# A change to a kernel

A Trainium2 kernel in raw Bass. Each change is traced through the code before it is run; then its result is given, and at the end why.

## The kernel

This version passes the check below. Parts that the changes do not touch are left out, as marked.

~~~python
from contextlib import ExitStack
import concourse.bass as bass
from concourse import mybir
F32 = mybir.dt.float32
BF16 = mybir.dt.bfloat16
I32 = mybir.dt.int32
ALU = mybir.AluOpType
ACT = mybir.ActivationFunctionType
AX = mybir.AxisListType.X
B, T, D = 16, 256, 256
P = 128
C = D // P
TT = T // P
H = 16
DH = D // H
HC = P // DH
RANK = 8
M = 20
MP = 24
NL = 11
MLP = 4 * D
EPS = 1e-5
# ... lines 23 to 52 stand in the diff
_at = 0
for _name, _n in (("self", C * D), ("gq", 2 * C * D), ("gk", 2 * C * D), ("gv", C * 2 * D),
                  ("q2", C * D), ("k2", C * D), ("v2", C * D), ("o2", C * D),
                  ("w1", C * MLP), ("w2", MLP // P * D),
# ... lines 57 to 60 left out
V_COLS = {}
# ... lines 62 to 69 left out
R_COLS = {"bv2": (0, D), "bq3": (D, D), "bv3": (2 * D, D), "wl": (3 * D, NL), "bb": (3 * D + NL, 1)}
# ... lines 71 to 79 left out
class Progress:
# ... lines 81 to 83 left out
    def inc(self, s, name):
        assert self.names[self.next[s] % len(self.names)] == name, (name, self.names[self.next[s] % len(self.names)])
        self.next[s] += 1
        return self.sems[s], 1
    def at(self, s, it, name):
        return self.sems[s], it * len(self.names) + self.names.index(name) + 2
    def before(self, s, it, name):
        return self.sems[s], (it - 1) * len(self.names) + self.names.index(name) + 2
    def past(self, s, it):
        return self.sems[s], it * len(self.names) + 1
    def begin(self, engine):
        for sem in self.sems:
            engine.sem_inc(sem, 1)
def build(nc, x_in, cond_in, adj_in, w_in, v_in, r_in, s_in, low_in, out):
    ctx = ExitStack()
    with ctx:
        def sb(name, shape, dt=F32):
            return ctx.enter_context(nc.sbuf_tensor(name, shape, dt))
        def sem(name):
            return ctx.enter_context(nc.semaphore(name))
        def progress(name, names):
            return Progress([sem(f"{name}_{s}") for s in range(SLOTS)], names.split())
        W = sb("W", [P, W_TOTAL])
        V = sb("V", [P, V_TOTAL])
        R = sb("R", [P, R_TOTAL])
        par_all = sb("par_all", [P, B, NPAR])
# ... lines 110 to 116 stand in the diff
        def w(name, a):
            lo, n = W_COLS[name]
            return W[:, lo:lo + n].rearrange("p (a n) -> p a n", a=a)
        def vec(name):
            lo, n = V_COLS[name]
            return V[:, lo:lo + n]
        def row(name):
            lo, n = R_COLS[name]
# ... lines 125 to 127 left out
        SL = []
        for s in range(SLOTS):
            o = Slot()
            def own(name, shape, dt=F32, s=s):
                return sb(f"{name}{s}", shape, dt)
# ... lines 133 to 147 left out
            o.cond = own("cond_", [P, TT, 2 * M])
            o.mask = own("mask", [P, TT, 2 * M])
            o.bias = own("bias", [P, TT, 2 * M])
# ... lines 151 to 166 stand in the diff
            o.gq = st[:, 2400:2400 + C * T].rearrange("p (c t) -> p c t", c=C)
# ... lines 168 to 178 stand in the diff
            o.kT = pf[:, 0:512].rearrange("p (t c) -> p t c", t=TT)
            o.vt = pf[:, 512:1024].rearrange("p (t c) -> p t c", t=TT)
            o.ke = pf[:, 1024:1536].rearrange("p (c t) -> p c t", c=C)
# ... lines 182 to 184 left out
            o.q3 = o.big[:, 0:2, :]
            o.q3s = o.big[:, 2:4, :]
            o.kf = o.big[:, 4:6, :]
# ... lines 188 to 202 stand in the diff
        hT = sb("hT", [P, C, 32])
        wsb = SL[0].big[:, 0:2, :].rearrange("p a t -> p (a t)")
        sil = sb("sil", [P, C * B])
        sil2 = sb("sil2", [P, C * B])
        e1 = sb("e1", [P, 2 * C, B])
        ld_small = sem("ld_small")
        ld_start = sem("ld_start")
        ld_low = [sem(f"ld_low{i}") for i in range(2)]
# ... lines 211 to 222 stand in the diff
        pre_dve = sem("pre_dve")
# ... lines 224 to 229 stand in the diff
        pe_gat = progress("pe_gat", "sum self q0 k q1 v s0 s1 t0 t1 pv")
        act_gat = progress("act_gat", "e0 e1 t0 t1")
        dve_gat = progress("dve_gat", "cond adjw vb mask neg bias zq sf sfrep q0 kb kbd q1 vbd "
                           "m0 a0 x0 d0 m1 a1 x1 d1 s0 r0 s1 r1 o0 o1 x2")
        LN = "mean var"
# ... lines 235 to 252 stand in the diff
            return {f"{name}{i}": (lambda it, s, o, i=i: stage(it, s, o, i)) for i in range(n)}
        def phase(engine, order, stages, a, lin, first):
            parts = {"A": a, "L": lin, "F": first}
# ... lines 256 to 269 left out
        def _(sp):
            sp.dma_start(V[:, :], v_in).then_inc(ld_small, 16)
            sp.dma_start(ct[:, :], cond_in).then_inc(ld_small, 16)
# ... lines 273 to 339 stand in the diff
            n = 0
            pool.memset(ident[:, :], 0.0).then_inc(pool_mask, 1)
            n += 1
# ... lines 343 to 348 left out
            for t, size, g in ((blk16, DH, HC), (blk24, MP, 4)):
                pool.affine_select(out=t[:, :, :], in_=t[:, :, :], compare_op=ALU.is_ge, fill=0.0, base=0,
                                   pattern=[[-size, g], [0, DH]], channel_multiplier=1).then_inc(pool_mask, 1)
                n += 1
                pool.wait_ge(pool_mask, n)
                mark(pool.affine_select(out=t[:, :, :], in_=t[:, :, :], compare_op=ALU.is_ge, fill=0.0, base=size - 1,
                                        pattern=[[size, g], [0, DH]], channel_multiplier=-1))
            mark(pool.memset(mean_w[:, :], 1.0 / D))
            mark(pool.memset(ones_b[:, :], 1.0))
# ... lines 358 to 364 stand in the diff
                b = it * SLOTS + s
# ... lines 366 to 373 stand in the diff
                    .then_inc(*pool_p.inc(s, "low"))
            def params(it, s, o):
                b = it * SLOTS + s
                pool.wait_ge(*dve_lin.past(s, it))
                pool.tensor_copy(o.par[:, :], par_all[:, bass.ds(b, 1), NLOW:NPAR].rearrange("p o n -> p (o n)"))\
                    .then_inc(*pool_p.inc(s, "par"))
                pool.memset(o.P[:, :, :, M:MP], 0.0).then_inc(*pool_p.inc(s, "pads"))
            def gat_norm(it, s, o, t):
                pool.wait_ge(*dve_gat.at(s, it, f"r{t}"))
# ... lines 383 to 390 stand in the diff
                p.begin(pe)
            def mm(out_, lhsT, rhs, start=True, stop=True):
                return pe.matmul(out_, lhsT, rhs, start=start, stop=stop)
# ... lines 394 to 406 left out
            pe.wait_ge(const_done, N_CONST)
# ... lines 408 to 415 left out
            pe.wait_ge(pre_dve, 2)
# ... lines 417 to 419 left out
            pe.wait_ge(pre_dve, 7)
# ... lines 421 to 425 left out
            def modulations():
                pe.wait_ge(pre_dve, 5)
# ... lines 428 to 439 left out
            for p in range(4):
# ... lines 441 to 448 left out
                last.then_inc(pre_pe, 1)
                pe.wait_ge(pre_act, 5 + p)
                pe.wait_ge(pre_dve, PART_STORED[p - 1] if p else 7)
# ... lines 452 to 458 stand in the diff
                    pe.wait_ge(*dve_lin.before(s, it, "t"))
                for f in range(2):
                    for c in range(C):
# ... lines 462 to 468 left out
                last.then_inc(*pe_low.inc(s, "y1"))
            def low_2(it, s, o):
                pe.wait_ge(*dve_low.at(s, it, "y1"))
# ... lines 472 to 480 left out
            def low_4(it, s, o):
# ... lines 482 to 484 left out
                last.then_inc(*pe_low.inc(s, "x1"))
            def gat_sum(it, s, o):
                pe.wait_ge(*dve_low.at(s, it, "x1"))
                for c in range(C):
                    last = mm(G[:, s, 1, 0:T], mean_w[:, :], o.x1[:, c, :], c == 0, c == C - 1)
                last.then_inc(*pe_gat.inc(s, "sum"))
# ... lines 491 to 525 left out
            def gat_turn(it, s, o, t):
                pe.wait_ge(*pool_g.at(s, it, f"p{t}"))
                pe.wait_ge(*(dve_gat.at(s, it, "m1") if t == 0 else act_gat.at(s, it, "t0")))
# ... lines 529 to 532 left out
            def gat_values(it, s, o):
                pe.wait_ge(*act_gat.at(s, it, "t1"))
# ... lines 535 to 539 left out
                last.then_inc(*pe_gat.inc(s, "pv"))
# ... lines 541 to 551 left out
            def att_q(it, s, o):
                pe.wait_ge(*dve_ln[0].at(s, it, "xm"))
                dense_f(G[:, s, 0, :], w("q2", C), o.xm).then_inc(*pe_att.inc(s, "q"))
            def att_k(it, s, o):
                dense_f(G[:, s, 1, :], w("k2", C), o.xm).then_inc(*pe_att.inc(s, "k"))
# ... lines 557 to 603 stand in the diff
                for t in range(TT):
                    for g in range(4):
                        last = pe.transpose(G[:, s, t, g * P:(g + 1) * P], o.oraw[:, g, t * P:(t + 1) * P], ident[:, :])
                last.then_inc(*pe_att.inc(s, "ot"))
            def att_back(it, s, o):
                pe.wait_ge(*dve_att.at(s, it, "yq"))
                yq = o.yq.rearrange("p (t g) l -> p t (g l)", t=TT)
# ... lines 611 to 614 left out
                last.then_inc(*pe_att.inc(s, "yt"))
            def att_out(it, s, o):
                pe.wait_ge(*act_att.at(s, it, "y"))
                dense_f(G[:, s, 1, :], w("o2", C), o.yF).then_inc(*pe_att.inc(s, "o"))
# ... lines 619 to 625 left out
            def mlp_down(it, s, o, m):
                if m == 0:
                    pe.wait_ge(*act_mlp.at(s, it, "h3"))
# ... lines 629 to 671 left out
            run(pe, ORDER["PE"], {
                "low1": low_1, "low2": low_2, "low3": low_3, "low4": low_4,
                "sum": gat_sum, "self": gat_self,
                "gq0": gat_query_0, "gk": gat_keys, "gq1": gat_query_1, "gv": gat_vals,
                **each("s", gat_scores, TT), **each("t", gat_turn, TT),
                "pv": gat_values,
# ... lines 678 to 684 stand in the diff
                **each("h", mlp_up, 4),
                "w2a": lambda it, s, o: mlp_down(it, s, o, 0), "w2b": lambda it, s, o: mlp_down(it, s, o, 1),
                "n2a": lambda it, s, o: mean(it, s, o, 2, o.x2, dve_mlp.at(s, it, "x4")),
# ... lines 688 to 693 left out
        def _(act):
# ... lines 695 to 698 left out
            act.wait_ge(const_done, N_CONST)
            act.wait_ge(pre_dve, 1)
            act.activation(cstat[:, 8:9], cstat[:, 7:8], ACT.Ln, bias=eps_c[0:B, :]).then_inc(pre_act, 1)
            act.wait_ge(pre_act, 1)
            act.activation(cstat[:, 9:10], cstat[:, 8:9], ACT.Exp, scale=-0.5).then_inc(pre_act, 1)
            act.activation(sil2[:, :], vec("cond"), ACT.Exp, scale=-1.0).then_inc(pre_act, 1)
# ... lines 705 to 707 left out
            act.activation(hT[:, 1, 0:B], A1[:, B:2 * B], ACT.Gelu, bias=vec("b1")[:, 1:2]).then_inc(pre_act, 1)
            half = W_COLS["q2"][0]
            for p in range(4):
                act.wait_ge(pre_pe, PART_DONE[p])
                act.activation(wsb[:, :], A2, ACT.Copy).then_inc(pre_act, 1)
# ... lines 713 to 730 left out
            def rstd(it, s, o, i):
                act.wait_ge(*pe_ln[i].at(s, it, "var"))
                act.activation(o.rstd[:, :], G[:, s, 0, 0:T], ACT.Ln, bias=eps_c[:, :])\
# ... lines 734 to 753 stand in the diff
                    .then_inc(*act_att.inc(s, f"e{u}"))
            def att_o(it, s, o):
                act.wait_ge(*pe_att.at(s, it, "p3"))
                act.activation(o.oraw.rearrange("p g t -> p (g t)"),
                               G[:, s, :, :].rearrange("p a n -> p (a n)"), ACT.Copy)\
                    .then_inc(*act_att.inc(s, "o"))
            def att_y(it, s, o):
                act.wait_ge(*pe_att.at(s, it, "yt"))
                act.activation(o.yF[:, :, :].rearrange("p c t -> p (c t)"), G[:, s, 0, :], ACT.Copy)\
                    .then_inc(*act_att.inc(s, "y"))
# ... lines 764 to 791 left out
            def lin_tanh(it, s, o):
                act.wait_ge(*dve_ln[3].at(s, it, "xm"))
                act.activation(o.sq[:, :, :], o.xm[:, :, :], ACT.Tanh).then_inc(*act_lin.inc(s, "tanh"))
# ... lines 795 to 798 left out
            run(act, ORDER["ACT"], {
                "exp": lambda it, s, o: act.preload_act_table_set("natural_log_exp_and_others"),
                "gelu": lambda it, s, o: act.preload_act_table_set("gelu_and_others"),
# ... lines 802 to 809 stand in the diff
                "lq": lin_exp_q, "lk": lin_exp_k, "lqt": lin_turned_q, "lkt": lin_turned_k, "ly": lin_y,
                "n3a": lambda it, s, o: square(it, s, o, 3), "n3b": lambda it, s, o: rstd(it, s, o, 3),
                "tanh": lin_tanh, "lo": store})
        @block.vector
        def _(dve):
# ... lines 815 to 818 left out
            def done(ins):
                nonlocal n
                n += 1
                ins.then_inc(pre_dve, 1)
            dve.wait_ge(ld_small, 48)
            stat = sem("stat")
# ... lines 825 to 828 left out
            dve.wait_ge(pre_dve, 1)
# ... lines 830 to 832 left out
            dve.wait_ge(pre_dve, 3)
            done(dve.reciprocal(sil2[:, :], sil2[:, :]))
            dve.wait_ge(pre_dve, 4)
# ... lines 836 to 841 left out
            dve.tensor_tensor(vec("gbout")[:, 0:C], vec("gbout")[:, 0:C], vec("gbout")[:, C:2 * C], ALU.add)\
# ... lines 843 to 847 left out
            def modulations():
# ... lines 849 to 851 left out
                dve.tensor_tensor(par_all[:, :, MOD:AFF].rearrange("p b k -> p k b"), mods,
                                  vec("bc").unsqueeze(2).to_broadcast([P, 6 * C, B]), ALU.add).then_inc(stat, 1)
# ... lines 854 to 856 left out
                for k in (1, 4):
                    q = par_all[:, :, MOD + k * C:MOD + (k + 1) * C]
                    dve.tensor_scalar(q, q, 1.0, None, ALU.add).then_inc(stat, 1)
                dve.tensor_scalar(e1[:, 0:C, :], e1[:, 0:C, :], 1.0, 0.5, ALU.add, ALU.mult).then_inc(stat, 1)
                dve.tensor_scalar(e1[:, C:2 * C, :], e1[:, C:2 * C, :], 0.5, None, ALU.mult).then_inc(stat, 1)
# ... lines 862 to 867 left out
            for p in range(4):
# ... lines 869 to 871 left out
                lo = p * C * RANK
                done(dve.tensor_tensor(
                    par_all[:, :, lo:lo + 16].rearrange("p b (a j) -> p j a b", j=4),
                    A0.rearrange("p (j a b) -> p j a b", j=4, a=4)[:, :, :, 0:B],
                    vec("b2")[:, lo:lo + 16].rearrange("p (a j) -> p j a", j=4).unsqueeze(3).to_broadcast([P, 4, 4, B]),
# ... lines 877 to 882 stand in the diff
                    .then_inc(*dve_low.inc(s, "bb"))
                dve.wait_ge(*pe_low.at(s, it, "y1"))
                dve.tensor_copy(o.y1[0:RANK, :], G[0:RANK, s, 0, 0:T]).then_inc(*dve_low.inc(s, "y1"))
            def low_3(it, s, o):
                dve.wait_ge(*pe_low.at(s, it, "z"))
                dve.tensor_copy(o.y1[0:RANK, :], G[0:RANK, s, 1, 0:T]).then_inc(*dve_low.inc(s, "z"))
            def low_4(it, s, o):
                dve.wait_ge(*pe_low.at(s, it, "x1"))
                dve.tensor_tensor(o.x1[:, :, :], G[:, s, 0, :].rearrange("p (c t) -> p c t", c=C), o.x[:, :, :],
                                  ALU.add).then_inc(*dve_low.inc(s, "x1"))
            def gat_adj(it, s, o):
                dve.wait_ge(ld_adj[s], it * 16 + 16)
                adj = o.adj.rearrange("p t (m l) -> p (t m) l", l=NL)
                adjw = o.adjw.rearrange("p t (m l) -> p (t m) l", l=NL)
                flat = [x[:, :, :].rearrange("p t m -> p (t m)") for x in (o.cond, o.mask, o.bias)]
                dve.tensor_reduce(flat[0], adj, AX, ALU.add).then_inc(*dve_gat.inc(s, "cond"))
# ... lines 899 to 901 left out
                dve.tensor_reduce(flat[2], adjw, AX, ALU.add).then_inc(*dve_gat.inc(s, "vb"))
                dve.tensor_scalar(flat[1], flat[0], 0.0, None, ALU.is_gt).then_inc(*dve_gat.inc(s, "mask"))
                dve.wait_ge(*dve_gat.at(s, it, "mask"))
                dve.tensor_scalar(flat[0], flat[1], -NEG, NEG, ALU.mult, ALU.add).then_inc(*dve_gat.inc(s, "neg"))
                dve.wait_ge(*dve_gat.at(s, it, "neg"))
                dve.scalar_tensor_tensor(out=flat[2], in0=flat[2], scalar=row("bb"), in1=flat[0],
                                         op0=ALU.add, op1=ALU.add).then_inc(*dve_gat.inc(s, "bias"))
            def gat_zero(it, s, o):
                dve.wait_ge(*pool_p.at(s, it, "par"))
                dve.wait_ge(*pe_gat.at(s, it, "sum"))
# ... lines 912 to 963 left out
            def gat_sums(it, s, o, t):
# ... lines 965 to 971 left out
                dve.reciprocal(o.ri[:, :], o.sm[:, :]).then_inc(*dve_gat.inc(s, f"r{t}"))
            def gat_out(it, s, o):
                dve.wait_ge(stored[s], it * 16 + 16)
                dve.wait_ge(*pe_gat.at(s, it, "pv"))
                for c in range(C):
                    dve.scalar_tensor_tensor(out=o.xc[:, c, :], in0=G[:, s, 0, c * T:(c + 1) * T],
                                             scalar=vec("gbout")[:, c:c + 1], in1=o.sf[:, c, :],
                                             op0=ALU.add, op1=ALU.add).then_inc(*dve_gat.inc(s, f"o{c}"))
                dve.wait_ge(*dve_gat.at(s, it, "o1"))
                dve.scalar_tensor_tensor(out=o.x2[:, :, :], in0=o.xc[:, :, :], scalar=0.0, in1=o.x1[:, :, :],
                                         op0=ALU.max, op1=ALU.add).then_inc(*dve_gat.inc(s, "x2"))
            def centre(it, s, o, i, src):
                dve.wait_ge(*pe_ln[i].at(s, it, "mean"))
                dve.tensor_tensor(o.xc[:, :, :], src[:, :, :], G[:, s, 1, 0:T].unsqueeze(1).to_broadcast([P, C, T]),
                                  ALU.subtract).then_inc(*dve_ln[i].inc(s, "xc"))
            def scale(it, s, o, i, gain, shift):
                dve.wait_ge(*act_ln[i].at(s, it, "rstd"))
                dve.tensor_tensor(o.xc[:, :, :], o.xc[:, :, :], o.rstd[:, :].unsqueeze(1).to_broadcast([P, C, T]),
                                  ALU.mult).then_inc(*dve_ln[i].inc(s, "xn"))
# ... lines 991 to 997 left out
            def att_qk(it, s, o, k):
                name, b = (("q", "bq2"), ("k", "bk2"))[k]
                dve.wait_ge(*pe_att.at(s, it, name))
# ... lines 1001 to 1004 left out
                last.then_inc(*dve_att.inc(s, name))
            def att_v(it, s, o):
                dve.wait_ge(*pe_att.at(s, it, "v"))
# ... lines 1008 to 1035 stand in the diff
                dve.reciprocal(o.ri[:, :], g[:, :, DH]).then_inc(*dve_att.inc(s, "ri"))
                dve.wait_ge(*dve_att.at(s, it, "ri"))
                dve.tensor_tensor(o.yq, g[:, :, 0:DH], o.ri[:, :].unsqueeze(2).to_broadcast([P, 2 * H, DH]),
                                  ALU.mult).then_inc(*dve_att.inc(s, "yq"))
            def gated(it, s, o, sems, pe_done, names, bank, bias, k, src, dst):
# ... lines 1041 to 1046 left out
                dve.tensor_tensor(dst[:, :, :], o.xc[:, :, :], src[:, :, :], ALU.add).then_inc(*sems.inc(s, names[1]))
            def lin_q(it, s, o):
# ... lines 1049 to 1054 left out
                dve.tensor_reduce(o.mx[:, :], groups, AX, ALU.max).then_inc(*dve_lin.inc(s, "mx"))
                dve.wait_ge(*dve_lin.at(s, it, "mx"))
                dve.tensor_tensor(groups, groups, o.mx[:, :].unsqueeze(2).to_broadcast([P, 2 * H, DH]),
                                  ALU.subtract).then_inc(*dve_lin.inc(s, "d"))
            def lin_k(it, s, o):
# ... lines 1060 to 1065 left out
                dve.tensor_reduce(o.nk[:, :], o.kf, AX, ALU.max, negate=True).then_inc(*dve_lin.inc(s, "nk"))
# ... lines 1067 to 1071 left out
            def lin_soft(it, s, o):
                groups = o.q3.rearrange("p t (h l) -> p (t h) l", l=DH)
                dve.wait_ge(*act_lin.at(s, it, "eq"))
                dve.tensor_reduce(o.sm[:, :], groups, AX, ALU.add).then_inc(*dve_lin.inc(s, "sm"))
# ... lines 1076 to 1078 left out
                dve.tensor_tensor(groups, groups, o.ri[:, :].unsqueeze(2).to_broadcast([P, 2 * H, DH]),
                                  ALU.mult).then_inc(*dve_lin.inc(s, "p"))
                dve.wait_ge(*act_lin.at(s, it, "ek"))
                dve.reciprocal(o.nk[:, :], o.ks[:, :]).then_inc(*dve_lin.inc(s, "rk"))
            def lin_ctx(it, s, o):
                dve.wait_ge(*pe_lin.at(s, it, "ctx"))
                dve.wait_ge(*dve_lin.at(s, it, "rk"))
# ... lines 1086 to 1091 left out
            def lin_silu(it, s, o):
                dve.wait_ge(*act_lin.at(s, it, "tanh"))
                dve.scalar_tensor_tensor(out=o.sq[:, :, :], in0=o.sq[:, :, :], scalar=1.0, in1=o.xm[:, :, :],
                                         op0=ALU.add, op1=ALU.mult).then_inc(*dve_lin.inc(s, "s"))
# ... lines 1096 to 1108 left out
            def norm_0(it, s, o):
                dve.wait_ge(*pool_p.at(s, it, "par"))
                scale(it, s, o, 0, mod(o, 1), mod(o, 0))
            run(dve, ORDER["DVE"], {
                "low1": low_1, "adj": gat_adj, "low3": low_3, "low4": low_4, "sum": gat_zero, "self": gat_self,
                "gq0": lambda it, s, o: gat_query(it, s, o, 0, o.gq), "gk": gat_keys,
                "gq1": lambda it, s, o: gat_query(it, s, o, 1, o.gq1), "gv": gat_vals,
# ... lines 1116 to 1124 stand in the diff
                "w2b": mlp_gate,
                "n2a": lambda it, s, o: centre(it, s, o, 2, o.x2),
                "n2b": lambda it, s, o: scale(it, s, o, 2, vec("n3g"), vec("n3b")),
# ... lines 1128 to 1132 left out
def kernel(**inputs):
# ... lines 1134 to 1136 left out
    x = {k: np.asarray(v) for k, v in inputs.items()}
    def rows(a):
        a = np.asarray(a)
# ... lines 1140 to 1148 stand in the diff
        "self": rows(w_self[:D]),
# ... lines 1150 to 1156 stand in the diff
    w_pack = np.concatenate([packs[k] for k in W_COLS], axis=1)
    vecs = {
# ... lines 1159 to 1166 stand in the diff
        "cond": x["cond_1024"].T.reshape(C, P, B).transpose(1, 0, 2).reshape(P, C * B),
    }
    v_pack = np.concatenate([vecs[k] for k in V_COLS], axis=1)
# ... lines 1170 to 1173 left out
    adj = x["mask_BxSxSx11_ik0"]
    adj = np.stack([adj[:, :, :M], adj[:, :M].transpose(0, 2, 1, 3)], axis=2).reshape(B, T, 2 * M * NL)
# ... lines 1176 to 1188 left out
~~~

## The check

Each version is built for the chip and then run in the instruction-level simulator with its race detector on. The run must end, and the outputs must be finite and agree with the reference within bounds. A version can fail by a data race, a semaphore race, a deadlock, NaN or inf, wrong values, a read of memory that it has not written, or a refusal by the build. The simulator fills memory that was never written with NaN and refuses most reads of bytes that still belong to an earlier tile. The race detector takes semaphore waits and drains, with what follows from them, as order. Queue order serves between TensorE's matmuls and transposes, except in the row-tile case below; on another engine it does not order a compute instruction's write after an earlier compute instruction's read, whatever the distance. It also counts as data races, when nothing orders them, two engines on one PSUM bank and 32-partition quadrant, reads included; two matmuls from different row tiles of one tiling mode into one bank and quadrant; and two Pool instructions in which different Q7 cores both read or both write the same 16 partitions, the cores being counted from each operand's start partition. A wait on an engine's compute instruction covers its earlier compute instructions. Most reads of SBUF or PSUM bytes last written under another tensor's name are refused, padding included.

## Change 1, to the kernel above

~~~diff
--- before.py
+++ after.py
@@ -23,30 +23,27 @@
 NEG = -9000000000000000.0
 SLOTS = 2
 PAIRS = B // SLOTS
-SPLIT_Q = (0, 0, 1, 1, 0, 2)
-SPLIT_K = (0, 1, 0, 1, 2, 0)
-KS = DH * len(SPLIT_Q)
-KM = KS + 2
-N_STACK = 4 + 3 + 1
+NR = 4
+HR = P // NR
 ORDER = {
     "PE": '''
-        L:n2a A:v L:n2b L:lq L:lk L:lv A:m0 A:m1 L:lqt L:lkt A:m2 A:m3 L:lc A:m4 A:x0 L:ly A:m5 L:n3a A:m6 A:m7
-        L:n3b A:x1 A:e0 A:e1 L:lo A:e2 A:e3 A:p0 A:e4 A:e5 F:low1 A:p1 F:low2 A:e6 A:e7 F:low3 A:p2 F:low4 A:p3
+        L:n2a A:v A:m0 L:n2b A:m1 L:lq L:lk A:x0 A:m2 L:lv L:lqt L:lkt A:m3 L:lc L:ly A:x1 A:e0 L:n3a F:low1
+        A:e1 L:n3b F:low2 A:p0 A:p1 A:e2 F:low3 L:lo A:e3 F:low4 A:p2 A:p3
         F:sum F:self A:ot F:gq0 A:yt F:gk A:wo F:gq1 F:gv A:n1a F:s0 A:n1b F:s1 A:h0 A:h1 F:t0 A:h2 F:t1 A:h3 F:pv
         A:w2a F:n0a F:n0b A:w2b F:q F:k
     '''.split(),
     "DVE": '''
-        L:n2a A:cq A:rk A:v A:ck L:n2b L:lq L:lk L:lv L:ls A:m0 A:m1 A:m2 A:m3 L:lc A:m4 A:x0 A:m5 L:n3a A:m6 A:m7
-        L:n3b A:x1 L:tanh L:lo F:low1 F:adj F:low3 F:low4 F:sum F:self A:ot F:gq0 F:gk A:wo F:gq1 F:gv A:n1a F:s0
-        A:n1b F:s1 F:r0 F:r1 F:pv F:n0a F:n0b A:w2b F:q F:rq F:k
+        L:n2a A:v A:m0 L:n2b A:m1 A:x0 L:lq L:lk A:m2 L:lv L:ls A:m3 A:x1 L:lc F:low1 L:n3a L:n3b F:adj
+        F:low3 L:tanh F:low4 L:lo F:sum F:self A:ot F:gq0 F:gk A:wo F:gq1 F:gv A:n1a F:s0
+        A:n1b F:s1 F:r0 F:r1 F:pv F:n0a F:n0b A:w2b F:q F:k
     '''.split(),
     "ACT": '''
-        L:n2a A:rk L:n2b L:lq L:lk L:lqt L:lkt L:ly L:n3a L:n3b A:gelu L:tanh A:exp A:e0 A:e1 A:e2 A:e3 A:e4 L:lo
-        A:e5 A:gelu F:low2 A:exp A:e6 A:e7 A:p3 A:yt A:n1a A:n1b F:s0 F:s1 A:gelu A:h0 A:h1 F:t0 A:h2 F:t1 A:h3
-        F:n0a A:exp F:n0b F:q F:rq F:k
+        L:n2a L:n2b A:x0 L:lq L:lk L:lqt L:lkt A:x1 L:ly A:e0 A:e1 L:n3a L:n3b A:e2 A:e3 A:gelu F:low2 L:tanh
+        A:exp A:e4 A:e5 A:e6 L:lo A:e7 A:p3 A:yt A:n1a A:n1b F:s0 F:s1 A:gelu A:h0 A:h1 F:t0 A:h2 F:t1 A:h3
+        F:n0a A:exp F:n0b F:k
     '''.split(),
     "POOL": '''
-        F:load F:par F:r0 F:r1
+        F:load F:par F:r0 F:r1 F:q
     '''.split(),
 }
 W_COLS = {}
@@ -110,7 +107,9 @@
         ident = sb("ident", [P, P])
         mean_w = sb("mean_w", [P, P])
         eps_c = sb("eps_c", [P, 1])
-        ones_b = sb("ones_b", [P, 2 * H * T // P], BF16)
+        ones_b = sb("ones_b", [P, P], BF16)
+        ident_b = sb("ident_b", [P, P], BF16)
+        parity = sb("parity", [P, 2])
         blk16 = sb("blk16", [P, HC, DH])
         blk24 = sb("blk24", [4 * MP, 4, DH])
         probs = sb("probs", [P, 4, 4, T])
@@ -151,16 +150,17 @@
             o.mx = own("mx", [P, 2 * H])
             o.sm = own("sm", [P, 2 * H])
             o.ri = own("ri", [P, 2 * H])
-            o.stack = own("stack", [P, 2 * H * T], BF16)
-            o.parts = own("parts", [P, 3 * 2 * C * T], BF16)
+            o.arena = own("arena", [P, 4096])
+            o.parts = own("parts", [P, 1536])
             o.vp = own("vp", [P, TT, H, 2 * DH])
             o.yF = own("yF", [P, C, T])
-            o.mx2 = own("mx2_", [P, TT, H])
-            o.nmx = own("nmx", [H // 2, 2, 2, T], BF16)
+            o.mx2 = own("mx2_", [P, C, TT * 2 * NR])
+            o.nmt = own("nmt", [P, C, TT * 2 * NR, HR], BF16)
+            o.nmx = own("nmx", [P, C, 2 * T], BF16)
             o.ks = own("ks", [P, C])
             o.nk = own("nk", [P, C])
             o.ctx = own("ctx_", [P, C, P])
-            st = o.stack[:, :].bitcast(F32)
+            st = o.arena
             o.adj = st[:, 0:880].bitcast(I32).rearrange("p (t n) -> p t n", t=TT)
             o.adjw = st[:, 880:1760].rearrange("p (t n) -> p t n", t=TT)
             o.S = st[:, 1760:1760 + 2 * H * M].rearrange("p (g m) -> p g m", m=M)
@@ -168,11 +168,10 @@
             o.kbd = st[:, 2912:2912 + 2 * C * HC * M].rearrange("p (g h m) -> p g h m", h=HC, m=M)
             o.sf = st[:, 3552:3552 + C * T].rearrange("p (c t) -> p c t", c=C)
             o.gq1 = o.xm
-            o.st = o.stack[:, :].rearrange("p (k h t) -> p k h t", k=2, h=H)
+            o.qz = st[:, 3072:4096].rearrange("p (c k t) -> p c k t", c=C, k=2)
+            o.kz = o.big[:, 4:8, :].rearrange("p (c k) t -> p c k t", c=C)
             o.qk = o.big[:, 0:4, :].rearrange("p (k c) t -> p k c t", k=2)
-            o.rest = o.big[:, 4:8, :].rearrange("p (k c) t -> p k c t", k=2)
-            o.part = o.parts[:, :].rearrange("p (j k c t) -> p j k c t", j=3, k=2, c=C)
-            pf = o.parts[:, :].bitcast(F32)
+            pf = o.parts
             o.P = pf[:, :].rearrange("p (t h m) -> p t h m", t=TT, m=MP)
             o.oraw = pf[:, 0:1024].rearrange("p (g t) -> p g t", g=4)
             o.yq = pf[:, 1024:1536].rearrange("p (g l) -> p g l", l=DH)
@@ -188,15 +187,13 @@
             SL.append(o)
         G = ctx.enter_context(nc.psum_tensor("G", [P, SLOTS, 2, 512], F32))
         SS = ctx.enter_context(nc.psum_tensor("SS", [P, 2, 1024], F32))
-        scr = [nc.dram_tensor(f"scr{s}", [3, 2, C * P, T], BF16, kind="Internal").ap() for s in range(SLOTS)]
-        ones_d = nc.dram_tensor("ones_d", [2, H * T], BF16, kind="Internal").ap()
         start_w = probs[:, :, :, :].rearrange("p a b t -> p (a b t)")
         sw_f = SL[1].big[:, 0:4, :].rearrange("p a t -> p (a t)")
         def sw(name, a):
             lo, n = S_COLS[name]
             src = start_w[:, lo:lo + n] if lo + n <= 4096 else sw_f[:, lo - 4096:lo + n - 4096]
             return src.rearrange("p (a n) -> p a n", a=a)
-        low_w = [SL[s].stack[:, :].bitcast(F32).rearrange("p (c n) -> p c n", c=C) for s in range(SLOTS)]
+        low_w = [SL[s].arena[:, :].rearrange("p (c n) -> p c n", c=C) for s in range(SLOTS)]
         ct = sb("ct", [B, D])
         cstat = sb("cstat", [B, 16])
         cT = sb("cT", [P, C, B])
@@ -211,12 +208,7 @@
         ld_w = sem("ld_w")
         ld_x = [sem(f"ld_x{s}") for s in range(SLOTS)]
         ld_adj = [sem(f"ld_adj{s}") for s in range(SLOTS)]
-        first_out = [sem(f"first_out{s}") for s in range(SLOTS)]
-        third_out = [sem(f"third_out{s}") for s in range(SLOTS)]
-        stacked = [sem(f"stacked{s}") for s in range(SLOTS)]
         stored = [sem(f"stored{s}") for s in range(SLOTS)]
-        ones_out = sem("ones_out")
-        maxima = [[sem(f"maxima{i}_{s}") for s in range(SLOTS)] for i in range(2)]
         const_done = sem("const_done")
         pool_mask = sem("pool_mask")
         pre_pe = sem("pre_pe")
@@ -224,6 +216,7 @@
         pre_act = sem("pre_act")
         pool_p = progress("pool_par", "low par pads")
         pool_g = progress("pool_gat", "p0 p1")
+        pool_a = progress("pool_att", "z0 z1")
         pe_low = progress("pe_low", "bb y1 y2 z x1")
         act_low = progress("act_low", "g")
         dve_low = progress("dve_low", "bb y1 z x1")
@@ -235,18 +228,16 @@
         pe_ln = [progress(f"pe_ln{i}", LN) for i in range(4)]
         act_ln = [progress(f"act_ln{i}", "sq ln rstd") for i in range(4)]
         dve_ln = [progress(f"dve_ln{i}", "xc xn xm") for i in range(4)]
-        pe_att = progress("pe_att", "q k v m0 m1 m2 m3 m4 x0 m5 m6 m7 x1 "
-                          + " ".join(f"e{u}" + (f" p{u // 2 - 1}" if u % 2 and u > 1 else "") for u in range(8))
-                          + " p3 ot yt o")
-        act_att = progress("act_att", "c1q c2q c1k c2k " + " ".join(f"e{u}" for u in range(8)) + " o y")
-        dve_att = progress("dve_att", "q rq k cq rk vp ck m0 m1 m2 m3 m4 hi0 lo0 m5 m6 m7 hi1 lo1 ri yq t x3")
+        pe_att = progress("pe_att", "q k v m0 m1 x0 m2 m3 x1 e0 e1 p0 p1 e2 e3 p2 p3 ot yt o")
+        act_att = progress("act_att", "z0 z1 n0 n1 e0 e1 e2 e3 e4 e5 e6 e7 o y")
+        dve_att = progress("dve_att", "q k vp m0 m1 m2 m3 hi0 lo0 m4 m5 m6 m7 hi1 lo1 ri yq t x3")
         pe_mlp = progress("pe_mlp", "h0 h1 h2 h3 w2")
         act_mlp = progress("act_mlp", "h0 h1 h2 h3")
         dve_mlp = progress("dve_mlp", "t x4")
         pe_lin = progress("pe_lin", "q k v qT kT ctx y o")
         act_lin = progress("act_lin", "eq ek qT kT y tanh")
         dve_lin = progress("dve_lin", "q mx d k nk v sm ri p rk ctx s t out")
-        N_CONST = 7 + SLOTS * 4
+        N_CONST = 7 + SLOTS * 5
         PART_DONE, PART_STORED = (4, 6, 9, 11), (10, 11, 16, 17)
         block = ctx.enter_context(nc.Block())
         def each(name, stage, n):
@@ -273,67 +264,15 @@
             sp.dma_start(R[:, :], r_in.to_broadcast([P, R_TOTAL])).then_inc(ld_small, 16)
             sp.dma_start(start_w[:, 0:4096], s_in[:, 0:4096]).then_inc(ld_start, 16)
             sp.dma_start(sw_f, s_in[:, 4096:]).then_inc(ld_start, 16)
-            sp.wait_ge(const_done, N_CONST)
-            sp.dma_start(ones_d.rearrange("a (p n) -> (a p) n", n=2 * H * T // P), ones_b[:, :]).then_inc(ones_out, 16)
             for p in range(4):
                 if p >= 2:
                     sp.wait_ge(pre_pe, PART_DONE[p - 2])
                 sp.dma_start(low_w[p % 2], low_in[p]).then_inc(ld_low[p % 2], 16)
-            sp.wait_ge(ones_out, 16)
-            def snapped(pair):
-                sm, n = pair
-                return sm, n if isinstance(n, int) else sp.snap(n)
-            def stack_counts(it, s):
-                return [snapped(x) for x in (act_att.at(s, it, "c1k"), act_att.at(s, it, "c2k"), dve_att.at(s, it, "ck"),
-                                             dve_gat.at(s, it, "x2"), (first_out[s], it * 32 + 32),
-                                             (third_out[s], it * 16 + 16))]
-            def stack(s, counts):
-                o = SL[s]
-                first, second, third, graph_read, first_two_out, last_out = counts
-                sp.wait_ge(*graph_read)
-                sp.dma_start(o.st[KS:KM, 1, :, :].rearrange("p h t -> p (h t)"), ones_d).then_inc(stacked[s], 16)
-                for j, (ready, out_sem) in enumerate(((first, first_out), (second, first_out), (third, third_out))):
-                    sp.wait_ge(*ready)
-                    sp.dma_start(scr[s][j].rearrange("k (c p) t -> p (k c) t", p=P),
-                                 o.part[:, j].rearrange("p k c t -> p (k c) t"))\
-                        .then_inc(out_sem[s], 16)
-                def gather(k, j, n, src):
-                    sp.dma_start(o.st[j * DH:(j + n) * DH, k, :, :].rearrange("p h t -> p (h t)"), src)\
-                        .then_inc(stacked[s], 16)
-                def rows_of(k, parts):
-                    return scr[s][parts, k].rearrange("j (c h) t -> j c (h t)", c=DH)
-                sp.wait_ge(*first_two_out)
-                for j in range(2):
-                    gather(0, 2 * j, 2, rows_of(0, slice(j, j + 1)).to_broadcast([2, DH, H * T]))
-                    gather(1, 2 * j, 2, rows_of(1, slice(0, 2)))
-                sp.wait_ge(*last_out)
-                gather(0, 4, 2, rows_of(0, slice(0, 3, 2)))
-                for j in (4, 5):
-                    gather(1, j, 1, rows_of(1, slice(SPLIT_K[j], SPLIT_K[j] + 1)))
-            def negmax_counts(it, s):
-                return [snapped(dve_att.at(s, it, f"lo{i}")) for i in range(2)]
-            def negmax(s, counts):
-                for i, count in enumerate(counts):
-                    sp.wait_ge(*count)
-                    for j in range(2):
-                        sp.dma_start(SL[s].st[KS + j:KS + j + 1, 0, i * H // 2:(i + 1) * H // 2, :],
-                                     SL[s].nmx[:, i, j, :]).then_inc(maxima[i][s], 16)
-            last = PAIRS - 1
-            stack(0, stack_counts(0, 0))
-            negmax(0, negmax_counts(0, 0))
-            stack(1, stack_counts(0, 1))
-            with sp.Fori(0, last) as it:
-                counts = [negmax_counts(it, 1), stack_counts(it + 1, 0), negmax_counts(it + 1, 0), stack_counts(it + 1, 1)]
-                negmax(1, counts[0])
-                stack(0, counts[1])
-                negmax(0, counts[2])
-                stack(1, counts[3])
-            negmax(1, negmax_counts(last, 1))
             for s in range(SLOTS):
                 sp.wait_ge(stored[s], 16 * (PAIRS + 1))
         @block.gpsimd
         def _(pool):
-            for p in (pool_p, pool_g):
+            for p in (pool_p, pool_g, pool_a):
                 p.begin(pool)
             def mark(ins):
                 ins.then_inc(const_done, 1)
@@ -358,7 +297,7 @@
             mark(pool.memset(eps_c[:, :], EPS))
             mark(pool.memset(hT[:, :, :], 0.0))
             for o in SL:
-                for t in (o.bbT[:, :, :, :], o.y1[:, :], o.sfrep[:, :, :, :]):
+                for t in (o.bbT[:, :, :, :], o.y1[:, :], o.sfrep[:, :, :, :], o.nmt[:, :, :, :]):
                     mark(pool.memset(t, 0.0))
                 mark(pool.memset(o.vp[:, :, :, :], 1.0))
             def load(it, s, o):
@@ -366,8 +305,8 @@
                 pool.wait_ge(*dve_low.past(s, it))
                 pool.dma_start(o.x[:, :, :], x_in[bass.ds(b, 1)].rearrange("o p c t -> p (o c) t")).then_inc(ld_x[s], 16)
                 if isinstance(it, int) and it == 0:
-                    pool.wait_ge(pre_dve, 17)
-                pool.wait_ge(*pe_att.past(s, it))
+                    pool.wait_ge(pre_dve, 19)
+                pool.wait_ge(*dve_gat.past(s, it))
                 pool.dma_start(o.adj, adj_in[bass.ds(b, 1)].rearrange("o (t p) n -> p (o t) n", p=P)).then_inc(ld_adj[s], 16)
                 pool.wait_ge(*pe_low.past(s, it))
                 pool.tensor_copy(o.par_low[:, :], par_all[:, bass.ds(b, 1), 0:NLOW].rearrange("p o n -> p (o n)"))\
@@ -383,8 +322,13 @@
                 pool.tensor_tensor(o.P[:, t, :, 0:M], o.P[:, t, :, 0:M],
                                    o.ri[:, :].unsqueeze(2).to_broadcast([P, 2 * H, M]), ALU.mult)\
                     .then_inc(*pool_g.inc(s, f"p{t}"))
+            def att_queries(it, s, o):
+                pool.wait_ge(*dve_att.at(s, it, "q"))
+                for k in range(2):
+                    pool.tensor_tensor(o.qz[:, :, k, :], o.qk[:, 0], parity[:, k:k + 1].unsqueeze(2)
+                                       .to_broadcast([P, C, T]), ALU.mult).then_inc(*pool_a.inc(s, f"z{k}"))
             run(pool, ORDER["POOL"], {
-                "load": load, "par": params, **each("r", gat_norm, TT)})
+                "load": load, "par": params, **each("r", gat_norm, TT), "q": att_queries})
         @block.tensor
         def _(pe):
             for p in (pe_low, pe_gat, *pe_ln, pe_att, pe_mlp, pe_lin):
@@ -452,7 +396,7 @@
                 for j in range(4):
                     last = pe.transpose(A0[:, j * P:(j + 1) * P], wsb[:, j * P:(j + 1) * P], ident[:, :])
                 last.then_inc(pre_pe, 1)
-            pe.wait_ge(pre_dve, 17)
+            pe.wait_ge(pre_dve, 19)
             def low_1(it, s, o):
                 pe.wait_ge(*pool_p.at(s, it, "low"))
                 if not isinstance(it, int):
@@ -557,47 +501,56 @@
             def att_v(it, s, o):
                 pe.wait_ge(*dve_att.at(s, it, "q"))
                 dense_t(G[:, s, 0, :], w("v2", C), o.xm).then_inc(*pe_att.inc(s, "v"))
+            def tile(r):
+                return slice(r * HR, (r + 1) * HR)
+            def bank(r):
+                return SS[:, r // 2, r % 2 * 2 * T:(r % 2 + 1) * 2 * T]
             def att_max(it, s, o, u):
+                c, t = u // TT, u % TT
                 if u == 0:
-                    pe.wait_ge(stacked[s], (it + 1) * 16 * N_STACK)
-                if u >= 2:
-                    pe.wait_ge(*dve_att.at(s, it, f"m{u - 2}"))
-                elif s:
-                    pe.wait_ge(*act_att.at(0, it, f"e{u + 6}"))
+                    pe.wait_ge(*act_att.at(s, it, "z1"))
+                    if s:
+                        pe.wait_ge(*act_att.at(0, it, "e7"))
+                    else:
+                        pe.wait_ge(*act_att.past(1, it))
                 else:
-                    pe.wait_ge(*act_att.past(1, it))
-                for k in range(2):
-                    for t in range(TT):
-                        h = 2 * u + k
-                        last = mm(SS[:, u % 2, (k * TT + t) * T:(k * TT + t + 1) * T],
-                                  o.st[0:KS, 0, h, t * P:(t + 1) * P], o.st[0:KS, 1, h, :])
+                    pe.wait_ge(*dve_att.at(s, it, f"m{2 * u - 1}"))
+                for r in range(NR):
+                    last = mm(bank(r), o.qk[tile(r), 0, c, t * P:(t + 1) * P],
+                              o.kz[tile(r), c, :, :].rearrange("p k t -> p (k t)"))
                 last.then_inc(*pe_att.inc(s, f"m{u}"))
-            def att_turn_max(it, s, o, i):
-                pe.wait_ge(*dve_att.at(s, it, f"m{4 * i + 3}"))
+            def att_turn_max(it, s, o, c):
+                pe.wait_ge(*dve_att.at(s, it, f"lo{c}"))
+                if c:
+                    pe.wait_ge(*act_att.at(s, it, "n0"))
                 for t in range(TT):
-                    last = pe.transpose(G[0:H // 2, s, 1, i * T + t * P:i * T + (t + 1) * P],
-                                        o.mx2[:, t, i * H // 2:(i + 1) * H // 2], ident[:, :])
-                last.then_inc(*pe_att.inc(s, f"x{i}"))
+                    for k in range(2):
+                        i = (t * 2 + k) * NR
+                        last = mm(G[:, s, 1, k * T + t * P:k * T + (t + 1) * P],
+                                  o.nmt[:, c, i:i + NR, :].rearrange("p i j -> p (i j)"), ident_b[:, :])
+                last.then_inc(*pe_att.inc(s, f"x{c}"))
             def att_exp(it, s, o, u):
-                if u % 4 == 0:
-                    pe.wait_ge(maxima[u // 4][s], (it + 1) * 32)
-                if u >= 2:
-                    pe.wait_ge(*act_att.at(s, it, f"e{u - 2}"))
+                c, t = u // TT, u % TT
+                if t == 0:
+                    pe.wait_ge(*act_att.at(s, it, f"n{c}"))
+                if u == 0:
+                    pe.wait_ge(*pool_a.at(s, it, "z1"))
+                    pe.wait_ge(*dve_att.at(s, it, "m7"))
                 else:
-                    pe.wait_ge(*dve_att.at(s, it, f"m{u + 6}"))
-                for k in range(2):
-                    for t in range(TT):
-                        h = 2 * u + k
-                        last = mm(SS[:, u % 2, (k * TT + t) * T:(k * TT + t + 1) * T],
-                                  o.st[0:KM, 1, h, t * P:(t + 1) * P], o.st[0:KM, 0, h, :])
+                    pe.wait_ge(*act_att.at(s, it, f"e{2 * u - 1}"))
+                for r in range(NR):
+                    mm(bank(r), o.qk[tile(r), 1, c, t * P:(t + 1) * P],
+                       o.qz[tile(r), c, :, :].rearrange("p k t -> p (k t)"), True, False)
+                for r in range(NR):
+                    last = mm(bank(r), ones_b[r * HR:r * HR + 2, :], o.nmx[r * HR:r * HR + 2, c, :], False, True)
                 last.then_inc(*pe_att.inc(s, f"e{u}"))
             def values(it, s, o, g):
-                pe.wait_ge(*act_att.at(s, it, f"e{2 * g + 1}"))
+                c, i = g // 2, g % 2
+                pe.wait_ge(*act_att.at(s, it, f"e{2 * (c * TT + TT - 1) + i}"))
                 for t in range(TT):
                     for a in range(4):
-                        u, k = (4 * g + a) // 2, a % 2
-                        last = mm(G[32 * a:32 * a + 32, s, g // 2, g % 2 * T:(g % 2 + 1) * T],
-                                  o.vp[:, t, 4 * g + a, :], probs[:, u % 4, k * TT + t, :], t == 0, t == TT - 1)
+                        last = mm(G[32 * a:32 * a + 32, s, c, i * T:(i + 1) * T],
+                                  o.vp[:, t, 4 * g + a, :], probs[:, 2 * t + i, a, :], t == 0, t == TT - 1)
                 last.then_inc(*pe_att.inc(s, f"p{g}"))
             def att_turn(it, s, o):
                 pe.wait_ge(*act_att.at(s, it, "o"))
@@ -678,7 +631,7 @@
                 "n0a": lambda it, s, o: mean(it, s, o, 0, o.x2, dve_gat.at(s, it, "x2")),
                 "n0b": lambda it, s, o: var(it, s, o, 0),
                 "q": att_q, "k": att_k, "v": att_v,
-                **each("m", att_max, 8), **each("x", att_turn_max, 2), **each("e", att_exp, 8), **each("p", values, 4),
+                **each("m", att_max, 4), **each("x", att_turn_max, 2), **each("e", att_exp, 4), **each("p", values, 4),
                 "ot": att_turn, "yt": att_back, "wo": att_out,
                 "n1a": lambda it, s, o: mean(it, s, o, 1, o.x1, dve_att.at(s, it, "x3")),
                 "n1b": lambda it, s, o: var(it, s, o, 1),
@@ -734,20 +687,20 @@
                     .then_inc(*act_ln[i].inc(s, "ln"))
                 act.wait_ge(*act_ln[i].at(s, it, "ln"))
                 act.activation(o.rstd[:, :], o.rstd[:, :], ACT.Exp, scale=-0.5).then_inc(*act_ln[i].inc(s, "rstd"))
-            def att_part_1(it, s, o, k):
-                name = "qk"[k]
-                act.wait_ge(*dve_att.at(s, it, name))
-                act.activation(o.part[:, 0, k], o.qk[:, k], ACT.Copy).then_inc(*act_att.inc(s, f"c1{name}"))
-            def att_part_2(it, s, o, k):
-                name = "qk"[k]
-                act.wait_ge(*dve_att.at(s, it, f"r{name}"))
-                act.activation(o.part[:, 1, k], o.rest[:, k], ACT.Copy).then_inc(*act_att.inc(s, f"c2{name}"))
+            def att_keys(it, s, o):
+                act.wait_ge(*dve_att.at(s, it, "k"))
+                for k in range(2):
+                    act.activation(o.kz[:, :, k, :], o.qk[:, 1], ACT.Copy, scale=parity[:, k:k + 1])\
+                        .then_inc(*act_att.inc(s, f"z{k}"))
+            def att_negmax(it, s, o, c):
+                act.wait_ge(*pe_att.at(s, it, f"x{c}"))
+                act.activation(o.nmx[:, c, :], G[:, s, 1, :], ACT.Copy).then_inc(*act_att.inc(s, f"n{c}"))
             def att_exp(it, s, o, u):
-                act.wait_ge(*pe_att.at(s, it, f"e{u}"))
+                act.wait_ge(*pe_att.at(s, it, f"e{u // 2}"))
                 if u >= 4:
-                    act.wait_ge(*pe_att.at(s, it, f"p{(u - 4) // 2}"))
+                    act.wait_ge(*pe_att.at(s, it, f"p{u % 2}"))
                 elif s:
-                    act.wait_ge(*pe_att.at(0, it, f"p{u // 2 + 2}"))
+                    act.wait_ge(*pe_att.at(0, it, f"p{2 + u % 2}"))
                 else:
                     act.wait_ge(*pe_att.past(1, it))
                 act.activation(probs[:, u % 4, :, :].rearrange("p a t -> p (a t)"), SS[:, u % 2, :], ACT.Exp)\
@@ -802,8 +755,7 @@
                 "low2": low_gelu,
                 **each("s", gat_exp, TT), **each("t", gat_turned, TT),
                 "n0a": lambda it, s, o: square(it, s, o, 0), "n0b": lambda it, s, o: rstd(it, s, o, 0),
-                "q": lambda it, s, o: att_part_1(it, s, o, 0), "k": lambda it, s, o: att_part_1(it, s, o, 1),
-                "rq": lambda it, s, o: att_part_2(it, s, o, 0), "rk": lambda it, s, o: att_part_2(it, s, o, 1),
+                "k": att_keys, **each("x", att_negmax, 2),
                 **each("e", att_exp, 8), "p3": att_o, "yt": att_y,
                 "n1a": lambda it, s, o: square(it, s, o, 1), "n1b": lambda it, s, o: rstd(it, s, o, 1), **each("h", mlp_gelu, 4),
                 "n2a": lambda it, s, o: square(it, s, o, 2), "n2b": lambda it, s, o: rstd(it, s, o, 2),
@@ -877,6 +829,8 @@
                     ALU.add))
             dve.wait_ge(const_done, N_CONST)
             assert n == 17
+            done(dve.tensor_reduce(parity[:, :], blk16[:, :, 0].rearrange("p (h k) -> p k h", k=2), AX, ALU.add))
+            done(dve.tensor_copy(ident_b[:, :], ident[:, :]))
             def low_1(it, s, o):
                 dve.wait_ge(*pe_low.at(s, it, "bb"))
                 dve.tensor_copy(o.bbT[0:RANK, :, :, :].rearrange("p f c n -> p (f c n)"), G[0:RANK, s, 1, :])\
@@ -1008,28 +962,21 @@
                 dve.tensor_tensor(o.vp[:, :, :, 0:DH], G[:, s, 0, :].rearrange("p (t h l) -> p t h l", t=TT, h=H),
                                   row("bv2").rearrange("p (h l) -> p h l", h=H).unsqueeze(1)
                                   .to_broadcast([P, TT, H, DH]), ALU.add).then_inc(*dve_att.inc(s, "vp"))
-            def att_rest(it, s, o, k):
-                name = "qk"[k]
-                dve.wait_ge(*act_att.at(s, it, f"c1{name}"))
-                dve.tensor_tensor(o.rest[:, k], o.qk[:, k], o.part[:, 0, k], ALU.subtract)\
-                    .then_inc(*dve_att.inc(s, f"r{name}"))
-            def att_part_3(it, s, o, k):
-                name = "qk"[k]
-                dve.wait_ge(*act_att.at(s, it, f"c2{name}"))
-                dve.tensor_tensor(o.part[:, 2, k], o.rest[:, k], o.part[:, 1, k], ALU.subtract)\
-                    .then_inc(*dve_att.inc(s, f"c{name}"))
             def att_max(it, s, o, u):
+                c, t = u // TT, u % TT
                 dve.wait_ge(*pe_att.at(s, it, f"m{u}"))
-                dve.tensor_reduce(o.mx2[:, :, 2 * u:2 * u + 2].rearrange("p t k -> p k t"),
-                                  SS[:, u % 2, :].rearrange("p (k t n) -> p k t n", k=2, t=TT), AX, ALU.max)\
-                    .then_inc(*dve_att.inc(s, f"m{u}"))
-            def att_negmax(it, s, o, i):
-                dve.wait_ge(*pe_att.at(s, it, f"x{i}"))
-                mx = G[0:H // 2, s, 1, i * T:(i + 1) * T]
-                dve.tensor_scalar(o.nmx[:, i, 0, :], mx, -1.0, None, ALU.mult).then_inc(*dve_att.inc(s, f"hi{i}"))
-                dve.wait_ge(*dve_att.at(s, it, f"hi{i}"))
-                dve.scalar_tensor_tensor(out=o.nmx[:, i, 1, :], in0=mx, scalar=-1.0, in1=o.nmx[:, i, 0, :],
-                                         op0=ALU.mult, op1=ALU.subtract).then_inc(*dve_att.inc(s, f"lo{i}"))
+                mx = o.mx2[:, c, t * 2 * NR:(t + 1) * 2 * NR].rearrange("p (k r) -> p r k", k=2)
+                for i in range(2):
+                    dve.tensor_reduce(mx[:, 2 * i:2 * i + 2, :],
+                                      SS[:, i, :].rearrange("p (r k n) -> p r k n", r=2, k=2), AX, ALU.max)\
+                        .then_inc(*dve_att.inc(s, f"m{2 * u + i}"))
+            def att_negmax(it, s, o, c):
+                dve.wait_ge(*dve_att.at(s, it, f"m{4 * c + 3}"))
+                dve.tensor_scalar(o.nmt[:, c, :, 0], o.mx2[:, c, :], -1.0, None, ALU.mult)\
+                    .then_inc(*dve_att.inc(s, f"hi{c}"))
+                dve.wait_ge(*dve_att.at(s, it, f"hi{c}"))
+                dve.scalar_tensor_tensor(out=o.nmt[:, c, :, 1], in0=o.mx2[:, c, :], scalar=-1.0, in1=o.nmt[:, c, :, 0],
+                                         op0=ALU.mult, op1=ALU.subtract).then_inc(*dve_att.inc(s, f"lo{c}"))
             def att_norm(it, s, o):
                 dve.wait_ge(*pe_att.at(s, it, "ot"))
                 g = G[:, s, :, :].rearrange("p t (g n) -> p (t g) n", n=2 * DH)
@@ -1116,9 +1063,7 @@
                 **each("s", gat_soft, TT), **each("r", gat_sums, TT), "pv": gat_out,
                 "n0a": lambda it, s, o: centre(it, s, o, 0, o.x2), "n0b": norm_0,
                 "q": lambda it, s, o: att_qk(it, s, o, 0), "k": lambda it, s, o: att_qk(it, s, o, 1),
-                "v": att_v, "rq": lambda it, s, o: att_rest(it, s, o, 0), "rk": lambda it, s, o: att_rest(it, s, o, 1),
-                "cq": lambda it, s, o: att_part_3(it, s, o, 0), "ck": lambda it, s, o: att_part_3(it, s, o, 1),
-                **each("m", att_max, 8), **each("x", att_negmax, 2),
+                "v": att_v, **each("m", att_max, 4), **each("x", att_negmax, 2),
                 "ot": att_norm, "wo": att_gate,
                 "n1a": lambda it, s, o: centre(it, s, o, 1, o.x1),
                 "n1b": lambda it, s, o: scale(it, s, o, 1, mod(o, 4), mod(o, 3)),
@@ -1140,9 +1085,6 @@
         return a.reshape(-1, P, a.shape[1]).transpose(1, 0, 2).reshape(P, -1)
     def cols(v):
         return np.asarray(v).reshape(-1, P).T
-    def by_channel(a):
-        a = np.asarray(a)
-        return a.reshape(*a.shape[:-1], H, DH).swapaxes(-1, -2).reshape(a.shape)
     L1, L2, L3 = "L1_cond_", "L2_cond_", "L3_cond_"
     w_self = x[L1 + "W_self"].T
     packs = {
@@ -1150,7 +1092,7 @@
         "gq": np.concatenate([rows(m.T) for m in x[L1 + "Wq"]], axis=1),
         "gk": np.concatenate([rows(m.T) for m in x[L1 + "Wk"]], axis=1),
         "gv": rows(x[L1 + "Wout"].transpose(3, 0, 1, 2).reshape(D, 2 * D)),
-        "q2": rows(by_channel(x[L2 + "Wq"])), "k2": rows(by_channel(x[L2 + "Wk"])), "v2": rows(x[L2 + "Wv"]), "o2": rows(x[L2 + "Wo"]),
+        "q2": rows(x[L2 + "Wq"]), "k2": rows(x[L2 + "Wk"]), "v2": rows(x[L2 + "Wv"]), "o2": rows(x[L2 + "Wo"]),
         "w1": rows(x[L2 + "W1"]), "w2": rows(x[L2 + "W2"]),
         "q3": rows(x[L3 + "Wq"]), "k3": rows(x[L3 + "Wk"]), "v3": rows(x[L3 + "Wv"]), "o3": rows(x[L3 + "out_W"]),
     }
@@ -1159,8 +1101,8 @@
         "ln_g": cols(x["L0_cond_ln_g"]), "ln_b": cols(x["L0_cond_ln_b"]), "b1": cols(x["L0_cond_b1"]),
         "b2": x["L0_cond_b2"].reshape(4, C, P, RANK).transpose(2, 0, 1, 3).reshape(P, 64),
         "bself": cols(x[L1 + "b_self"]), "gbq": cols(x[L1 + "bq"].reshape(-1)), "gbk": cols(x[L1 + "bk"].reshape(-1)),
-        "gbout": cols(x[L1 + "bout"].reshape(-1)), "bc": cols(x[L2 + "bc"]), "bq2": cols(by_channel(x[L2 + "bq"])),
-        "bk2": cols(by_channel(x[L2 + "bk"])), "bo2": cols(x[L2 + "bo"]), "mb1": cols(x[L2 + "b1"]), "mb2": cols(x[L2 + "b2"]),
+        "gbout": cols(x[L1 + "bout"].reshape(-1)), "bc": cols(x[L2 + "bc"]), "bq2": cols(x[L2 + "bq"]),
+        "bk2": cols(x[L2 + "bk"]), "bo2": cols(x[L2 + "bo"]), "mb1": cols(x[L2 + "b1"]), "mb2": cols(x[L2 + "b2"]),
         "n3g": cols(x[L3 + "norm_g"]), "n3b": cols(x[L3 + "norm_b"]), "bk3": cols(x[L3 + "bk"]),
         "embb": cols(x[L3 + "emb_b"]), "sng": cols(x[L3 + "sn_g"]), "snb": cols(x[L3 + "sn_b"]),
         "ob3": cols(x[L3 + "out_b"]),
~~~

### Trace

1. Hunks in order.
- Constants: SPLIT_*, KS, KM and N_STACK go; NR=4 and HR=32 come. ORDER is rewritten for all four engines.
- SBUF: `ones_b` becomes [P,P] bf16; `ident_b`, `parity`, `arena`, `nmt` are new; `parts` is now F32; `mx2` and `nmx` are reshaped. Views `qz` (arena 3072:4096) and `kz` (big 4:8) are new.
- DRAM `scr`, `ones_d` and their semaphores go; `pool_a` comes; name lists of pe_att, act_att, dve_att change; N_CONST = 7 + SLOTS*5.
- SP: stack and negmax DMAs go. Pool: adj load waits on `dve_gat.past`; `att_queries` is new.
- PE: att_max, att_turn_max, att_exp, values are rewritten; att_max and att_exp use row tiles and SS banks. ACT: att_keys, att_negmax, att_exp. DVE: parity, ident_b, att_max, att_negmax.
- Host: `by_channel` goes.

2. Space. `arena` is 4096*4 = 16384 bytes, as was `stack` (8192*2). `parts` is 6144 bytes both ways. `nmt` adds 2*16*32*2 = 2048 per slot, `nmx` stays 2048, `ones_b` goes 128 to 256 bytes, `ident_b` 256, `parity` 8. Growth is about 4.5 KB; the total cannot be formed from the printed lines.

3. Constants. Pool marks per slot: bbT, y1, sfrep, nmt (4) and vp (1), so 5; N_CONST = 17 agrees with the loop. DVE has n = 17, then two `done` calls give 19, and PE and Pool wait for 19. ACT reads `parity` after `dve_att` "k", a later DVE instruction, so the earlier one is covered.

4. Do row tiles share a bank in att_max? `bank(r)` is `SS[:, r // 2, r % 2 * 512 ...]`: r = 0..3 gives the four 2 KiB banks, 512 columns each. In att_exp the second loop reads `ones_b[r*HR:r*HR+2]` at start partition 32r into bank r, the same row tile as the first matmul there. Distinct row tiles keep distinct banks, which satisfies the Trainium skill's PSUM page on row tiles.

5. Numbers. `parity[p,k]` sums blk16 over h with head parity k, so it is 1 for (p//16)%2 == k. Tile r, parity k of chunk c is head 8c+2r+k. mx2 index (t*2+k)*4+r matches `i = (t * 2 + k) * NR` in att_turn_max, whose output rows 32r and 32r+1 are hi and lo. probs slot u%4 = 2t+i, and a = 2(r%2)+k gives head 4g+a with g = 2c+i. `values` reads `probs[:, 2 * t + i, a, :]`. These agree.

6. probs reuse. u=4 and u=6 overwrite slots 0 and 2, read by p0; both wait `p{u % 2}` = p0. u=5 and u=7 wait p1. For u<4 with s=1 the wait is p2 or p3 of slot 0. No reader is missed.

7. qz and kz. `att_queries` waits dve_att "q", which DVE issues after x2 of the graph part, so sf is read by then; kbd's PE readers precede PE "q" on that queue. The adj load writes arena 0:880 while qz is 3072:4096: disjoint, so waiting only on `dve_gat.past` does not expose qz.

8. ORDER, which item each letter names. F ends a step with `F:q F:k` and the next step's A begins with `A:v`, so F is item n+1 when A is item n. L begins with n2a, which reads x2 after `dve_mlp` x4 from the previous A, so L is item n-1. With SLOTS = 2, L and F share a slot s; if L is (it-1, s), F is (it, s). The `run` and `phase` bodies are left out, but these dependences fix the assignment.

9. PE order was `... L:n3b ... L:lo A:e2 ... F:low1`; now it is `L:n3a F:low1 A:e1 L:n3b F:low2 ... F:low3 L:lo`. Do waits in low_1 still allow this? Its lines are `pe.wait_ge(*pool_p.at(s, it, "low"))`, `if not isinstance(it, int):`, then `pe.wait_ge(*dve_lin.before(s, it, "t"))`. `before` is `(it - 1) * len + index + 2`, exactly `at` for it-1. dve_lin has 14 names and "t" has index 12. For it = 1 the wait is on value 14; `begin` gives 1, and "q".."t" of item 0 give 13 more, so "t" itself is required.

10. Who raises "t"? `inc` asserts name order, so it comes after "s". "s" is in lin_silu, which waits `act_lin` "tanh", and ACT's tanh waits `dve_ln[3]` "xm". In the new DVE list, before L:tanh and L:lo, stands `F:low1`, ahead even of `L:n3a L:n3b`. DVE low_1 begins `dve.wait_ge(*pe_low.at(s, it, "bb"))`, followed by `pe_low` "y1". "bb" is raised by PE in low_1 after the wait in step 9.

11. The cycle: PE at F:low1 of (1,0) waits for dve_lin "t" of (0,0); DVE in order is held at F:low1 of (1,0) on pe_low "bb" of the same item and cannot reach L:tanh or L:lo. Independently, the lin output matmul is at PE's `L:lo`, also after F:low1. Could another engine supply "t"? Only DVE increments dve_lin past `begin`. Nothing breaks the loop.

12. Does the `isinstance` guard avoid it? The guard is false only for an int index. First-item stages use int 0, where no L exists. An F with it ≥ 1 beside L belongs to the rolled loop, whose index is not an int, so the wait is emitted on the first trip. If some trip were peeled with an int, the remaining trips would still meet it.

13. Removed semaphores: `stacked`, `maxima` and `ones_out` have no remaining waiter in the printed lines. After its setup loads SP waits only `stored` = 16*(PAIRS+1), which never arrives once PE and DVE stop.

14. Weighing: the new attention arithmetic, banks and reuse waits close. The reordered F:low1 meets a wait whose increment lies behind it on both PE and DVE. This holds on every schedule once the steady loop is entered. The prologue has no L, so it does not meet this fault. The forecast is a deadlock.

Verdict before the run: it deadlocks (chance of passing: 6 in 100).

### Result

The version deadlocked.

~~~text
DeadlockException: Deadlock detected!
simulate(): machine quiescent with 15 timeline(s) still parked — deadlock:
  Core 0: DVE waits for PE, PE waits for DVE.
  The program has branches, so an instruction said to be still to come may never run.
  Core 0: DVE is stuck at I-3781 (TensorCopy, kernel.py:836): pe_low_0 (Sem122) is 6 and must be >= 7. PE I-1043 (Matmult, kernel.py:407) would add 1, but comes 3 instructions after I-1040, where PE is stuck; 4 more instructions would add to it.
  Core 0: PE is stuck at I-1040 (Matmult, kernel.py:407): dve_lin_0 (Sem174) is 12 and must be >= 14. DVE I-3680 (TensorTensor, kernel.py:998) adds 1 on each pass of its loop, and DVE is stuck in that loop at I-3781; 27 more instructions would add to it.
  Core 0: PL is stuck at I-4988 (FusedRegOps, just before kernel.py:317): dve_lin_0 (Sem174)
~~~

## Why change 1 failed

Another version passed the same check. Against the failing version:

~~~diff
--- before.py
+++ after.py
@@ -27,19 +27,19 @@
 HR = P // NR
 ORDER = {
     "PE": '''
-        L:n2a A:v A:m0 L:n2b A:m1 L:lq L:lk A:x0 A:m2 L:lv L:lqt L:lkt A:m3 L:lc L:ly A:x1 A:e0 L:n3a F:low1
-        A:e1 L:n3b F:low2 A:p0 A:p1 A:e2 F:low3 L:lo A:e3 F:low4 A:p2 A:p3
+        L:n2a A:v A:m0 L:n2b A:m1 L:lq L:lk A:x0 A:m2 L:lv L:lqt L:lkt A:m3 L:lc L:ly A:x1 L:n3a A:e0 L:n3b
+        A:e1 L:lo A:p0 F:low1 A:p1 A:e2 F:low2 F:low3 A:e3 F:low4 A:p2 A:p3
         F:sum F:self A:ot F:gq0 A:yt F:gk A:wo F:gq1 F:gv A:n1a F:s0 A:n1b F:s1 A:h0 A:h1 F:t0 A:h2 F:t1 A:h3 F:pv
         A:w2a F:n0a F:n0b A:w2b F:q F:k
     '''.split(),
     "DVE": '''
-        L:n2a A:v A:m0 L:n2b A:m1 A:x0 L:lq L:lk A:m2 L:lv L:ls A:m3 A:x1 L:lc F:low1 L:n3a L:n3b F:adj
-        F:low3 L:tanh F:low4 L:lo F:sum F:self A:ot F:gq0 F:gk A:wo F:gq1 F:gv A:n1a F:s0
+        L:n2a A:v A:m0 L:n2b A:m1 A:x0 L:lq L:lk A:m2 L:lv L:ls A:m3 A:x1 L:lc L:n3a L:n3b L:tanh L:lo F:low1
+        F:adj F:low3 F:low4 F:sum F:self A:ot F:gq0 F:gk A:wo F:gq1 F:gv A:n1a F:s0
         A:n1b F:s1 F:r0 F:r1 F:pv F:n0a F:n0b A:w2b F:q F:k
     '''.split(),
     "ACT": '''
-        L:n2a L:n2b A:x0 L:lq L:lk L:lqt L:lkt A:x1 L:ly A:e0 A:e1 L:n3a L:n3b A:e2 A:e3 A:gelu F:low2 L:tanh
-        A:exp A:e4 A:e5 A:e6 L:lo A:e7 A:p3 A:yt A:n1a A:n1b F:s0 F:s1 A:gelu A:h0 A:h1 F:t0 A:h2 F:t1 A:h3
+        L:n2a L:n2b A:x0 L:lq L:lk L:lqt L:lkt A:x1 L:ly L:n3a A:e0 A:e1 L:n3b A:gelu L:tanh A:exp A:e2 A:e3 L:lo
+        A:gelu F:low2 A:exp A:e4 A:e5 A:e6 A:e7 A:p3 A:yt A:n1a A:n1b F:s0 F:s1 A:gelu A:h0 A:h1 F:t0 A:h2 F:t1 A:h3
         F:n0a A:exp F:n0b F:k
     '''.split(),
     "POOL": '''
~~~

The stages are in an impossible order on in-order engine streams. For later items PE's `low_1` has `pe.wait_ge(*dve_lin.before(s, it, "t"))`. "t" has index 12 among 14 names, so item 1 needs 0·14 + 12 + 2 = 14. `dve_lin_0` is 12: 1 from `begin` plus the 11 names "q" to "ctx".

The missing "s" and "t" belong to `L:tanh` and `L:lo`. The failing DVE list puts `F:low1` straight after `L:lc`, before both. There DVE waits for `pe_low` "bb" of item 1, 5 + 0 + 2 = 7, while the semaphore is 6 after item 0. The matmuls that would raise it come 3 instructions or so after the one where PE is stuck. PE waits for DVE and DVE for PE.

PE's list also puts `F:low1` before `L:n3b` and `L:lo`, and ACT's puts `F:low2` before `L:tanh`, so moving DVE's entry alone would likely not free it.

The repair puts `L:lo` before `F:low1` on PE, `L:tanh L:lo` before `F:low1` on DVE, and `L:tanh` before `F:low2` on ACT. No wait is dropped, so it is a cure. The rule, that a stream cannot pass a wait whose increment lies behind it, comes from the code and the message. A chip would hang too (not run): the Trainium skill's page on debugging hangs lists unsatisfiable semaphore waits as a cause.

The trace in hindsight. The forecast was right, and by the right cause. Steps 9 to 11 decide it; their 14, the 14 names and index 12 recount correctly, and the message shows the same two waits.

Step 7 is headed "qz and kz" but closes nothing about `kz`. Step 10 follows "s" to ACT's tanh yet misses that ACT's list has `F:low2` ahead of `L:tanh`.

Steps 8 and 12 infer `run` and `phase`, which are left out; `pe_low_0` at 6 supports a stall on the second item of slot 0. Step 11's remark on the lin output matmul also rests on left-out lines.

The repair leaves the attention code, banks and space alone, so its pass settles the doubts of steps 2 to 7 for the simulator.

To carry over. When stages are reordered in per-engine lists, take each cross-item wait such as `before(s, it, "t")`, find the stage that raises it, and check on every engine in its chain that this stage's entries stand before the waiting one.
